# A change to a kernel

A Trainium2 kernel in raw Bass. Each change is traced through the code before it is run; then its result is given, and at the end why.

## The inputs

From the reference program:

~~~python
kernel_name = 'mk_hybrid_d1_jaxref_r8_bd9ab5'
~~~

The reference program's inputs, by name, type and shape:

~~~text
L0_attn_a_x: float32 [4, 1024, 256]
L0_attn_a_lora_start_indices: int32 [4]
L0_attn_a_Wq: float32 [256, 256]
L0_attn_a_Aq: float32 [4, 16, 256]
L0_attn_a_Bq: float32 [4, 256, 16]
L0_attn_a_Wk: float32 [256, 256]
L0_attn_a_Ak: float32 [4, 16, 256]
L0_attn_a_Bk: float32 [4, 256, 16]
L0_attn_a_Wv: float32 [256, 256]
L0_attn_a_Av: float32 [4, 16, 256]
L0_attn_a_Bv: float32 [4, 256, 16]
L0_attn_a_Wo: float32 [256, 256]
L0_attn_a_Ao: float32 [4, 16, 256]
L0_attn_a_Bo: float32 [4, 256, 16]
L0_attn_b_w_in: float32 [256, 1288]
L0_attn_b_conv_w: float32 [768, 4]
L0_attn_b_conv_b: float32 [768]
L0_attn_b_dt_bias: float32 [8]
L0_attn_b_A_log: float32 [8]
L0_attn_b_D: float32 [8]
L0_attn_b_norm_w: float32 [512]
L0_attn_b_w_out: float32 [512, 256]
L0_ffn_Wr: float32 [256, 4]
L0_ffn_br: float32 [4]
L0_ffn_Wg: float32 [4, 256, 1024]
L0_ffn_Wu: float32 [4, 256, 1024]
L0_ffn_Wd: float32 [4, 1024, 256]
~~~

## The kernel

This version passes the check below. Parts that the changes do not touch are left out, as marked.

~~~python
from contextlib import ExitStack
import numpy as np
import concourse.bass as bass
from concourse import mybir
F32 = mybir.dt.float32
F32R = mybir.dt.float32r
BF16 = mybir.dt.bfloat16
I32 = mybir.dt.int32
U32 = mybir.dt.uint32
ALU = mybir.AluOpType
ACT = mybir.ActivationFunctionType
AX = mybir.AxisListType.X
P = 128
BATCH, SEQ, D = 4, 1024, 256
DT = D // P
T = SEQ // P
NT = BATCH * T
# ... lines 18 to 21 left out
EXPERTS, FF = 4, 1024
# ... lines 23 to 25 left out
STATE, INNER, CONV, TAPS, MHEADS, HDIM = 128, 512, 768, 4, 8, 64
# ... lines 27 to 55 left out
    def __init__(self, eng, sem, base=0):
        self.eng, self.sem, self.base, self.n = eng, sem, base, 0
    def __call__(self, ins, wait=True):
# ... lines 59 to 62 left out
def row_stats(nc, step, tiles, stats, mean_var, var_eps, done):
    for t, x in enumerate(tiles):
        step(nc.vector.bn_stats(stats[:, t], x), wait=t + 1 == len(tiles))
    step(nc.vector.memset(var_eps, 0.0), wait=False)
# ... lines 67 to 74 left out
def attention(nc, X, C, A):
    HALF = T // 2
# ... lines 77 to 107 left out
        N = next(N for N in range(-1, UNITS * CORE) if issued_after(N) >= (p + 1) * NC)
# ... lines 109 to 112 left out
    LORA_AT, XT_AT, OUT_AT, QK_AT, V_AT, LORA_O_AT = (1, 4, 9), (6, 7, 12, 13), (15, 17, 19, 21), (3, 5, 7, 9), (3, 5, 7, 9), 13
# ... lines 114 to 156 left out
    with ExitStack() as held, ExitStack() as ctx:
        sems = Semaphores(nc, held)
        def sb(name, shape, dt=F32):
            return ctx.enter_context(nc.sbuf_tensor("a_" + name, shape, dt))
        def sem(name):
            return sems("a_" + name)
# ... lines 163 to 209 left out
        w_in, b_in, x_in, tables_in = sem("w_in"), sem("b_in"), [sem(f"x_in{b}") for b in range(BATCH)], sem("tables_in")
# ... lines 211 to 238 left out
        def keep(eng, blk, i):
# ... lines 240 to 243 left out
            for c, part in enumerate(((hi, hi, None, lo), (hi, lo, None, hi))[n]):
                if part is not None:
                    eng.dma_start(to[:, c], part).then_inc(scr_out[i % 2], 16)
        block = ctx.enter_context(nc.Block())
        @block.sync
        def _(sp):
            x = A["x"]
            for m, name in enumerate("qkvo"):
                sp.dma_start(w_nat[:, m], A["W" + name].rearrange("(t p) d -> p t d", p=P)).then_inc(w_in, 16)
# ... lines 253 to 291 left out
            def store_down(e):
                sp.wait_ge(wd_less, 4 * (e + 1))
                sp.dma_start(wd_rows[e, :, :, 1], wd_raw[e % 2].rearrange("p (t d) -> p t d", d=D)).then_inc(wd_out, 16)
# ... lines 295 to 372 left out
        def _(dve):
# ... lines 374 to 396 left out
            def norm(b, t):
# ... lines 398 to 403 left out
                nc.vector.tensor_scalar(xn[:, t % HALF], X[:, b * T + t], mean_var[:, b * T + t, 0:1],
                                        rstd[:, b * T + t:b * T + t + 1], ALU.subtract, ALU.mult).then_inc(xn_ready, 1)
# ... lines 406 to 432 left out
            def fold(p):
# ... lines 434 to 438 left out
                nc.vector.tensor_scalar(less[:, p % 2].rearrange("p (r t) -> p r t", r=2), at[:, :, :, 0], -1.0, None,
                                        ALU.mult).then_inc(less_ready, 1)
# ... lines 441 to 443 left out
            def turn_first(i):
                half = slice(i // 2 * 512, i // 2 * 512 + 512)
                dve.wait_ge(swap_in[i], 32)
                nc.vector.tensor_tensor(raw[:, i], raw[:, i], rope[:, 0, half], ALU.mult).then_inc(dve_step, 1)
# ... lines 448 to 506 left out
        def _(pool):
# ... lines 508 to 518 left out
            def rotate(blk, i, part):
                half = slice(i // 2 * 512, i // 2 * 512 + 512)
                base = (4 * (blk - 1) + i) * 2
                if part == 0:
                    pool.wait_ge(swap_in[i], 32 * (blk + 1))
                    nc.gpsimd.tensor_tensor(raw[:, i], raw[:, i], rope[:, 0, half], ALU.mult).then_inc(pool_step, 1)
# ... lines 525 to 530 left out
            def remainder(blk, i):
                pool.wait_ge(high_ready, 4 * blk + i + 1)
                hi, lo = parts(blk, i)
                nc.gpsimd.tensor_tensor(lo, raw[:, i], hi, ALU.subtract).then_inc(low_ready, 1)
# ... lines 535 to 553 left out
            def scale(B, c):
# ... lines 555 to 557 left out
                nc.gpsimd.tensor_tensor(out_t[:, k, c * 512:(c + 1) * 512], out_t[:, k, c * 512:(c + 1) * 512], den[:, c],
                                        ALU.mult).then_inc(normed, 1)
            def lower_down(e, k):
                pool.wait_ge(wd_rounded, 4 * e + k + 1)
                part = wd_raw[e % 2][:, 512 * k:512 * k + 512]
                high_part = wd_high[e % 2][k // 2][:, 512 * (k % 2):512 * (k % 2) + 512]
                nc.gpsimd.tensor_tensor(part.bitcast(F32R), part, high_part, ALU.subtract).then_inc(wd_less, 1)
# ... lines 565 to 582 left out
            ROPE_AT = {6: (0, 0), 7: (0, 1), 8: (0, 2), 9: (1, 0), 10: (1, 1), 11: (1, 2), 12: (2, 0), 13: (2, 1),
                       14: (2, 2), 15: (0, 3), 17: (1, 3), 19: (3, 0), 21: (3, 1), 23: (3, 2)}
            for U in range(UNITS):
                b, g = U // GROUPS, U % GROUPS
                more = b + 1 < BATCH
                for n in range(CORE):
                    if DIAG[n // 2]:
                        mask(U, n)
                    if g % 2 == 1 and more and n in ROPE_AT:
                        i, part = ROPE_AT[n]
# ... lines 593 to 619 left out
        def _(act):
            def evacuate(e):
# ... lines 622 to 624 left out
                if what == "xt":
                    if k >= 1 and i == 0:
                        act.wait_ge(piece_ps, max(PIECE_NO["qk", 2 * k - 1, 3], PIECE_NO["v", k - 1, 3]) + 1)
                    nc.scalar.copy(x_t[:, i % 2, i // 2 * 512:i // 2 * 512 + 512], bank).then_inc(piece_act, 1)
                elif what == "qk":
                    if k >= 1:
                        act.wait_ge(low_ready, 4 * (k - 1) + i + 1)
                    nc.scalar.copy(raw[:, i], bank).then_inc(piece_act, 1)
                elif what == "v":
# ... lines 634 to 638 left out
                    nc.scalar.copy(to, bank.rearrange("p (t h d) -> p t h d", t=2, h=HEADS)).then_inc(piece_act, 1)
                else:
                    if k >= 2:
                        act.wait_ge(rows_in[(k - 2) % BUFS], 32 * ((k - 2) // BUFS + 1))
                    nc.scalar.copy(less_t[:, k % 2].bitcast(F32R), bank[0:2 * T, 0:P]).then_inc(piece_act, 1)
            def round_high(blk, i):
# ... lines 645 to 649 left out
                nc.scalar.copy(parts(blk, i)[0].bitcast(F32R), raw[:, i]).then_inc(high_ready, 1)
            def take_sums(U, c):
# ... lines 652 to 655 left out
                nc.scalar.copy(acc[:, c], ps_a[:]).then_inc(acc_sb, 1)
# ... lines 657 to 665 left out
            def round_down(e, k):
# ... lines 667 to 669 left out
                nc.scalar.copy(high_part.bitcast(F32R), wd_raw[e % 2][:, 512 * k:512 * k + 512]).then_inc(wd_rounded, 1)
# ... lines 671 to 674 left out
            for m in range(4):
                act.wait_ge(wt_ps, m + 1)
                nc.scalar.copy(w_t[:, m], ps_e[:, m % HEAD_BANKS, :].rearrange("p (t d) -> p t d", t=DT)).then_inc(wt_sb, 1)
            act.dma_start(rope[:], A["rope"]).then_inc(rope_in, 16)
            for m in range(4):
                act.wait_ge(wt_ps, 5 + m)
                nc.scalar.copy(b_t[:, m], ps_e[0:64, (4 + m) % HEAD_BANKS, 0:D]).then_inc(wt_sb, 1)
# ... lines 682 to 715 left out
        def _(pe):
            ident = C["ident"]
            pe.wait_ge(w_in, 16 * 4)
# ... lines 719 to 752 left out
            def turn_x(b, i):
                bank = bank_of(("xt", b, i))
                d, half = i % 2, i // 2
                pe.wait_ge(xn_ready, b * T + half * HALF + HALF)
# ... lines 757 to 882 left out
def routed_ffn(nc, X, C, F, name):
# ... lines 884 to 888 left out
    with ExitStack() as held, ExitStack() as ctx:
        sems = Semaphores(nc, held)
        def sb(n, shape, dt=F32):
            return ctx.enter_context(nc.sbuf_tensor(name + n, shape, dt))
        def sem(n):
            return sems(name + n)
# ... lines 895 to 898 left out
        ps_y = ctx.enter_context(nc.psum_tensor(name + "ps_y", [P, 512], F32))
# ... lines 900 to 925 left out
        tiles = sb("tiles", [P, EXPERTS])
# ... lines 927 to 941 left out
        xn_t = later[:, 0:4096].rearrange("p (a g q) -> p a g q", a=DT, g=4)
# ... lines 943 to 958 left out
        w_in = [sem(f"w_in{e}") for e in range(EXPERTS)]
        sums_ps, sums_taken = sem("sums_ps"), sem("sums_taken")
        step_done, var_ready, rstd_ready = (sem(n) for n in ("step_done", "var_ready", "rstd_ready"))
        xt_ps, xt_sb, logits_ps, logits_sb, turned_ps, shifted, exp_ready = (
            sem(n) for n in ("xt_ps", "xt_sb", "logits_ps", "logits_sb", "turned_ps", "shifted", "exp_ready"))
# ... lines 964 to 985 left out
        def _(sp):
# ... lines 987 to 990 left out
            for e in range(EXPERTS):
                for k, w in enumerate(("Wg", "Wu")):
                    sp.dma_start(w_gu[:, e, :, k], F[w][e].rearrange("(t p) f -> p t f", p=P)).then_inc(w_in[e], 16)
# ... lines 994 to 1013 left out
        def _(dve):
# ... lines 1015 to 1019 left out
            step(nc.vector.tensor_copy(before_b[:], C["before"]))
# ... lines 1021 to 1028 left out
            def lower(n):
                e, d = PIECES[n]
                dve.wait_ge(hi_ready, n + 1)
                nc.vector.tensor_tensor(columns(e)[:, d].bitcast(F32R), columns(e)[:, d], w_hi[:, e, d].bitcast(F32),
                                        ALU.subtract).then_inc(lo_ready, 1)
# ... lines 1034 to 1038 left out
            nc.vector.tensor_copy(w_sums[:], ps_y[:, 0:EXPERTS]).then_inc(sums_taken, 1)
# ... lines 1040 to 1063 left out
            nc.vector.tensor_tensor(logits[:], logits[:], all_experts(best[:]), ALU.subtract).then_inc(shifted, 1)
# ... lines 1065 to 1099 left out
            step(nc.vector.tensor_tensor(at_slot[:, :, 1], at_slot[:, :, 0],
                                         C["tile_tokens"].unsqueeze(2).to_broadcast(wide), ALU.mult), wait=False)
            nc.vector.tensor_scalar(at_slot[:, :, 2], at_slot[:, :, 0], lanes[:, 0:1], None, ALU.mult).then_inc(slot_ready, 1)
# ... lines 1103 to 1143 left out
            def center(j):
# ... lines 1145 to 1147 left out
                nc.vector.tensor_scalar(xe_n[:, j % 2], xe[:, j % XE], xe_mv[:, j % 2, 0:1], xe_rs[:, j % 2:j % 2 + 1],
                                        ALU.subtract, ALU.mult).then_inc(xe_normed, 1)
            def take(j):
                dve.wait_ge(xe_ps, j + 1)
                nc.vector.tensor_copy(xe_hi[:], ps_x[:, 0:D]).then_inc(xe_sb, 1)
# ... lines 1153 to 1166 left out
            def result(j):
# ... lines 1168 to 1172 left out
                nc.vector.scalar_tensor_tensor(rows[:, j % 2], ps_y[:, D:2 * D], scale[:, j:j + 1], rows[:, j % 2],
                                               ALU.mult, ALU.add).then_inc(row_sb, 1)
# ... lines 1175 to 1244 left out
        def _(act):
            def raise_high(n):
                e, d = PIECES[n]
                act.wait_ge(w_in[e], 32)
                nc.scalar.copy(w_hi[:, e, d], columns(e)[:, d]).then_inc(hi_ready, 1)
            def turned(g):
# ... lines 1251 to 1253 left out
                nc.scalar.copy(xn_t[:, :, g % 4], (ps_g, ps_u)[g % 2][:]).then_inc(xt_sb, 1)
            def take_logits(h):
# ... lines 1256 to 1258 left out
                nc.scalar.copy(logits_t, ps_h[:, h]).then_inc(logits_sb, 1)
# ... lines 1260 to 1276 left out
            def activate(j):
# ... lines 1278 to 1280 left out
                nc.scalar.activation(gate, ps_g[:].rearrange("p b f -> p (b f)"), ACT.Silu).then_inc(gate_sb, 1)
            def hidden(j):
                act.wait_ge(ht_ps, j + 1)
                for c in range(2):
                    nc.scalar.copy(hid_hi[:, c * 512:(c + 1) * 512], ps_h[:, c]).then_inc(ht_hi, 1)
# ... lines 1286 to 1289 left out
        def _(pe):
            ident = C["ident"]
            def turn_group(g):
                if g >= 2:
                    pe.wait_ge(xt_sb, g - 1)
# ... lines 1295 to 1305 left out
            def route(h):
                pe.wait_ge(xt_sb, 4 * h + 4)
# ... lines 1308 to 1394 left out
            def down(j):
# ... lines 1396 to 1401 left out
                for f in range(FT):
                    if f % 4 == 0:
                        pe.wait_ge(ht_hi, 2 * j + f // 4 + 1)
                    nc.tensor.matmul(ps_y[:], hid_hi[:, f * P:(f + 1) * P], w[:, f], start=(f == 0), stop=False,
                                     skip_group_check=True)
                for f in range(FT):
                    if f % 4 == 0:
                        pe.wait_ge(ht_lo, 2 * j + f // 4 + 1)
                    last = nc.tensor.matmul(ps_y[:, 0:D], hid_lo[:, f * P:(f + 1) * P], w[:, f, 0:D], start=False,
# ... lines 1411 to 1421 left out
            for j in range(SLOTS):
                up(j, expert_of(j))
                if j == 0:
                    pe.wait_ge(weight_ready, 3)
                    find(1, ps_y, scale_ps)
# ... lines 1427 to 1433 left out
        sems.clear(name)
def mamba(nc, X, C, M):
    ZT = INNER // P
# ... lines 1437 to 1444 stand in the diff
        def sem(n):
            return C["sems"]("m_" + n)
# ... lines 1447 to 1454 stand in the diff
        dt_bias = sb("dt_bias", [P, MHEADS])
        a_neg = sb("a_neg", [P, 2, MHEADS])
        skip = sb("skip", [P, ZT])
        skip_m = sb("skip_m", [P, ZT, P])
# ... lines 1459 to 1462 left out
        xn = sb("xn", [P, T, D])
        xn_t = sb("xn_t", [P, DT, SEQ])
# ... lines 1465 to 1467 left out
        z_act = sb("z_act", [P, T, INNER])
        dtv = sb("dtv", [P, 6, T, MHEADS])
        dt = sb("dt", [P, T, MHEADS])
        dta = sb("dta", [P, T, MHEADS])
        acs = sb("acs", [P, 2, T, MHEADS])
        acs_t = sb("acs_t", [T * MHEADS, P])
        spread_acs = sb("spread_acs", [P, T, MHEADS, P])
        neg_acs = sb("neg_acs", [P, T, MHEADS])
        e_acs = sb("e_acs", [P, T, MHEADS])
        e_rest = sb("e_rest", [P, T, MHEADS])
        e_all = sb("e_all", [P, T, MHEADS])
        decay = sb("decay", [P, 2, MHEADS, P])
        mix = sb("mix", [P, 2, MHEADS, P])
        b_tok = sb("b_tok", [P, P])
        xdt = sb("xdt", [P, 2, MHEADS, HDIM])
# ... lines 1483 to 1489 stand in the diff
        rms = sb("rms", [P, 1])
        acs_d = nc.dram_tensor("m_acs_rows", (2, T, MHEADS, P), F32, kind="Internal").ap()
        loaded, fixed, step_done, act_fixed, stats_ready, rstd_ready, stats_step = (
            sem(n) for n in ("loaded", "fixed", "step_done", "act_fixed", "stats_ready", "rstd_ready", "stats_step"))
        xn_ready, xn_added, xt_ps, xt_sb, conv_ps, pre_ready, conv_ready, xbc_ready = (
            sem(n) for n in ("xn_ready", "xn_added", "xt_ps", "xt_sb", "conv_ps", "pre_ready", "conv_ready", "xbc_ready"))
        z_ps, z_ready, dt_ps, dt_used, dt_step, dt_exp, dta_ready, sums_ps, sums_ready, exps_ready = (
            sem(n) for n in ("z_ps", "z_ready", "dt_ps", "dt_used", "dt_step", "dt_exp", "dta_ready", "sums_ps",
# ... lines 1498 to 1500 left out
        turned_ps, gram_ps, b_ready, decay_ready, masked, mix_ready, xdt_ready, xds_ready = (
            sem(n) for n in ("turned_ps", "gram_ps", "b_ready", "decay_ready", "masked", "mix_ready", "xdt_ready",
                             "xds_ready"))
        diag_ps, off_ps, state_ps, state_ready, y_sum, y_ready, sq_ready, mean_ready, rms_ready = (
# ... lines 1505 to 1510 stand in the diff
            return v.rearrange("(a h) -> a h", a=1).to_broadcast([P, MHEADS])
        @block.sync
        def _(sp):
            sp.dma_start(w_in[:], M["w_in"].rearrange("(t p) e -> p t e", p=P)).then_inc(loaded, 16)
            sp.dma_start(a_neg[:, 0], spread(M["A_log"])).then_inc(loaded, 16)
            sp.dma_start(dt_bias[:], spread(M["dt_bias"])).then_inc(loaded, 16)
            with nc.allow_non_contiguous_dma(reason="a few hundred words of parameters"):
# ... lines 1518 to 1520 left out
                for k in range(2):
                    sp.dma_start(skip[k * HDIM:(k + 1) * HDIM, :],
                                 M["D"].rearrange("(a t two) -> two a t", a=1, two=2)[k].to_broadcast([HDIM, ZT])
                                 ).then_inc(loaded, 16)
            sp.dma_start(w_out[:], M["w_out"].rearrange("(t p) d -> p t d", p=P)).then_inc(loaded, 16)
            for b in range(BATCH):
# ... lines 1527 to 1534 left out
                for k in range(2):
                    sp.dma_start(
                        spread_acs[:, k * HALF:(k + 1) * HALF].rearrange("p t h l -> p (t h l)"),
                        acs_d[b % 2, k * HALF:(k + 1) * HALF].rearrange("(a t) h l -> a (t h l)", a=1).to_broadcast(
                            [P, HALF * MHEADS * P])).then_inc(acs_in[k], 16)
                if b >= 1:
                    sp.wait_ge(x_added, b * T)
# ... lines 1542 to 1544 left out
        def heads(v):
            return v.unsqueeze(2).to_broadcast([P, MHEADS, HDIM])
        def by_head(v):
            return v.rearrange("p (h f) -> p h f", h=MHEADS)
# ... lines 1549 to 1551 left out
        def _(dve):
            stat = Steps(dve, stats_step)
            def row_moments(b, tiles):
                if b >= 1:
                    dve.wait_ge(C["sems"](f"returned{b}"), 16)
                    for t in tiles:
                        stat(nc.vector.bn_stats(C["stats"][:, b * T + t], X[:, b * T + t]), wait=t == tiles[-1])
                for t in tiles:
                    stat(nc.vector.bn_aggr(mean_var[:, b * T + t], C["stats"][:, b * T + t]), wait=t == tiles[-1])
                some = slice(b * T + tiles[0], b * T + tiles[-1] + 1)
# ... lines 1562 to 1567 left out
            def norm(b, t):
                N = b * T + t
                dve.wait_ge(rstd_ready, b + 1)
                if b >= 1:
                    dve.wait_ge(xt_ps, 4 * (b - 1) + (2 if t < HALF else 4))
                    dve.wait_ge(xn_added, N - T + 1)
                nc.vector.tensor_scalar(xn[:, t], X[:, N], mean_var[:, N, 0:1], rstd[:, N:N + 1], ALU.subtract, ALU.mult
# ... lines 1575 to 1578 left out
            for k in range(ZT):
                step(nc.vector.tensor_scalar(w_out[:, k], w_out[:, k], norm_w[:, k:k + 1], None, ALU.mult))
                step(nc.vector.tensor_scalar(skip_m[:, k], C["ident"], skip[:, k:k + 1], None, ALU.mult))
            dve.wait_ge(act_fixed, 1)
            step(nc.vector.tensor_scalar(a_neg[:, 1], a_neg[:, 1], -1.0, None, ALU.mult))
            step = Steps(dve, step_done)
            def taps(b, n):
# ... lines 1586 to 1588 left out
                for k in (2, 1):
                    step(nc.vector.scalar_tensor_tensor(a, x[:, k:k + SEQ], conv_w[:, c, k:k + 1], a, ALU.mult, ALU.add))
                nc.vector.scalar_tensor_tensor(a, x[:, 0:SEQ], conv_w[:, c, 0:1], a, ALU.mult, ALU.add
                                               ).then_inc(conv_ready, 1)
# ... lines 1593 to 1599 stand in the diff
                nc.vector.scalar_tensor_tensor(flat(e), flat(v), -1.0, flat(v), ALU.mult, ALU.max).then_inc(dt_step, 1)
            def more_sizes(b):
                dve.wait_ge(dt_exp, b * 2 + 1)
# ... lines 1603 to 1605 left out
                step(nc.vector.tensor_tensor(r, e, r, ALU.subtract))
                step(nc.vector.reciprocal(q, u))
                step(nc.vector.tensor_tensor(r, r, q, ALU.mult))
# ... lines 1609 to 1611 left out
                nc.vector.tensor_tensor(dta[:], dt[:], a_neg[:, 1].unsqueeze(1).to_broadcast([P, T, MHEADS]), ALU.mult
                                        ).then_inc(dta_ready, 1)
            def sums(b):
# ... lines 1615 to 1617 left out
                    dve.wait_ge(decay_ready, 2 * T * b)
                nc.vector.tensor_copy(acs_t[:], ps_t[0:T * MHEADS, 0, 2 * T * MHEADS:2 * T * MHEADS + P]).then_inc(acs_sb, 1)
                two = ps_t[:, 0, 0:2 * T * MHEADS].rearrange("p (a t h) -> p a t h", a=2, t=T)
# ... lines 1621 to 1627 stand in the diff
                if N >= 2:
                    dve.wait_ge(xds_ready, N - 1)
                nc.vector.tensor_tensor(xdt[:, t % 2], by_head(ps_t[:, 0]), heads(dt[:, t]), ALU.mult
                                        ).then_inc(xdt_ready, 1)
            def mixes(b, t):
# ... lines 1633 to 1636 left out
                for k in range(2):
                    dve.wait_ge(decay_ready, 2 * N + k + 1)
                    some = slice(PER * k, PER * (k + 1))
                    nc.vector.tensor_tensor(mix[:, t % 2, some], decay[:, t % 2, some],
# ... lines 1641 to 1660 stand in the diff
                                        ).then_inc(mean_ready, 1)
            def last(N):
                dve.wait_ge(out_ps, N + 1)
                dve.wait_ge(rms_ready, N + 1)
# ... lines 1665 to 1670 stand in the diff
            step_sizes(0)
            for b in range(BATCH):
                more_sizes(b)
# ... lines 1674 to 1691 stand in the diff
                    middle(b, t)
                    if t >= 1:
# ... lines 1694 to 1699 stand in the diff
                    if t >= 2:
                        final_stats(b * T + t - 2)
# ... lines 1702 to 1711 stand in the diff
            dve.wait_ge(x_added, NT)
        @block.gpsimd
        def _(pool):
            def row_roots(b):
                pool.wait_ge(stats_ready, max(2 * b + 1, 1))
                some = slice(b * T, (b + 1) * T)
# ... lines 1718 to 1723 left out
            def mask(b, t):
                if t % HALF == 0:
                    pool.wait_ge(acs_in[t // HALF], 16 * (b + 1))
                nc.gpsimd.affine_select(spread_acs[:, t], spread_acs[:, t], [[0, MHEADS], [1, P]], ALU.is_ge, MASKED, base=0,
                                        channel_multiplier=-1).then_inc(masked, 1)
            def weigh(b, t):
                N = b * T + t
                pool.wait_ge(xdt_ready, N + 1)
                if t >= 1:
                    pool.wait_ge(state_ps, b * (T - 1) + t)
                nc.gpsimd.tensor_tensor(xds[:], xdt[:, t % 2], heads(e_rest[:, t]), ALU.mult).then_inc(xds_ready, 1)
            def gate(b, t):
                N = b * T + t
                pool.wait_ge(y_sum, N + 1)
                nc.gpsimd.tensor_tensor(y[:, t % 2], y[:, t % 2], by_head(z_act[:, t]), ALU.mult).then_inc(y_ready, 1)
            def root(N):
                pool.wait_ge(mean_ready, N + 1)
                if N >= 1:
                    pool.wait_ge(x_added, N)
# ... lines 1743 to 1745 left out
            for b in range(BATCH):
# ... lines 1747 to 1753 left out
                pool.wait_ge(z_ready, b * T + T)
# ... lines 1755 to 1765 left out
        def _(act):
            def turned_x(b, i):
# ... lines 1768 to 1771 left out
                nc.scalar.copy(xn_t[:, i % 2, i // 2 * 512:i // 2 * 512 + 512], ps_r[:, 1]).then_inc(xt_sb, 1)
# ... lines 1773 to 1778 left out
            def channels(b, n):
                c = ORDER[n]
                for k, bank in enumerate((ps_y, ps_o)):
# ... lines 1782 to 1785 left out
                    nc.scalar.copy(pre[:, n % 2, 3 + 512 * k:3 + 512 * (k + 1)], bank[:, 0])
                    nc.scalar.activation(conv[:, n % 2, 512 * k:512 * (k + 1)], bank[:, 0], ACT.Identity,
                                         scale=conv_w[:, c, 3:4], bias=conv_b[:, c:c + 1]).then_inc(pre_ready, 1)
            def channels_act(b, n):
                act.wait_ge(conv_ready, b * CT + n + 1)
# ... lines 1791 to 1799 stand in the diff
                                     ).then_inc(exps_ready, 1)
            def decays(b, t):
                N = b * T + t
                act.wait_ge(masked, N + 1)
                for k in range(2):
                    if N >= 2:
                        act.wait_ge(mix_ready, 2 * (N - 2) + k + 1)
                    for h in range(PER * k, PER * (k + 1)):
                        one = nc.scalar.activation(decay[:, t % 2, h], spread_acs[:, t, h], ACT.Exp,
                                                   bias=neg_acs[:, t, h:h + 1])
                    one.then_inc(decay_ready, 1)
            def keys(b, t):
                N = b * T + t
                act.wait_ge(turned_ps, N + 1)
                if N >= 1:
                    act.wait_ge(state_ps, b * (T - 1) + t)
                nc.scalar.copy(b_tok[:], ps_b[:, 0, P:2 * P]).then_inc(b_ready, 1)
# ... lines 1817 to 1820 left out
                nc.scalar.activation(square[:], y[:, N % 2].rearrange("p h f -> p (h f)"), ACT.Square,
                                     accum_out=sum_sq[:]).then_inc(sq_ready, 1)
            def turned(N):
# ... lines 1824 to 1830 stand in the diff
            nc.scalar.activation(a_neg[:, 1], a_neg[:, 0], ACT.Exp).then_inc(act_fixed, 1)
            sizes_exp(0)
            act.wait_ge(fixed, 2 + 2 * ZT + 1)
            for b in range(BATCH):
# ... lines 1835 to 1838 left out
                if b >= 1:
                    turned(b * T - 1)
                channels(b, 1)
# ... lines 1842 to 1856 stand in the diff
                        decays(b, t + 1)
                        keys(b, t + 1)
                    if t >= 1:
                        squares(b * T + t - 1)
# ... lines 1861 to 1867 stand in the diff
        @block.tensor
        def _(pe):
            ident = C["ident"]
            def turn_x(b, i):
                d, half = i % 2, i // 2
                pe.wait_ge(xn_ready, b * T + (half + 1) * HALF)
                if i >= 1:
                    pe.wait_ge(xt_sb, 4 * b + i)
                for t in range(HALF):
# ... lines 1877 to 1891 stand in the diff
                    if n == 0 and b >= 1:
                        pe.wait_ge(y_sum, b * T)
                    if n >= 1:
                        pe.wait_ge(pre_ready, 2 * (b * CT + n) + k - 1)
                    for d in range(DT):
                        one = nc.tensor.matmul(bank[:, 0], w_in[:, d, INNER + c * P:INNER + (c + 1) * P],
# ... lines 1898 to 1911 stand in the diff
                pe.wait_ge(dta_ready, b + 1)
                if b >= 1:
                    pe.wait_ge(xdt_ready, b * T)
                at = flat(dta[:])
                n = T * MHEADS
# ... lines 1917 to 1919 left out
            def tokens(b, t):
                N, s = b * T + t, slice(t * P, (t + 1) * P)
# ... lines 1922 to 1926 left out
                for k in range(ZT):
                    nc.tensor.transpose(ps_t[:, 0, k * P:(k + 1) * P], xbc[:, k, s], ident)
                nc.tensor.transpose(ps_b[:, 0, P:2 * P], xbc[:, 4, s], ident).then_inc(turned_ps, 1)
            def gram(b, t):
                N, s = b * T + t, slice(t * P, (t + 1) * P)
# ... lines 1932 to 1941 stand in the diff
                N = b * T + t
                pe.wait_ge(xds_ready, N + 1)
                nc.tensor.matmul(ps_s[:, 0], b_tok[:], xds[:].rearrange("p h f -> p (h f)"), start=True, stop=True
                                 ).then_inc(state_ps, 1)
            def skips(b, t):
                N, s = b * T + t, slice(t * P, (t + 1) * P)
                if N >= 1:
                    pe.wait_ge(y_sum, N)
                for k in range(ZT):
                    nc.tensor.matmul(ps_y[:, 0, k * P:(k + 1) * P], xbc[:, k, s], skip_m[:, k], start=(k == 0), stop=False,
                                     skip_group_check=True)
            def diagonal(b, t):
                N = b * T + t
                for h in range(MHEADS):
                    if h % PER == 0:
                        pe.wait_ge(mix_ready, 2 * N + h // PER + 1)
                    one = nc.tensor.matmul(ps_y[:, 0, h * HDIM:(h + 1) * HDIM], mix[:, t % 2, h], xdt[:, t % 2, h],
                                           start=False, stop=True, skip_group_check=True)
                one.then_inc(diag_ps, 1)
# ... lines 1961 to 1967 stand in the diff
                one.then_inc(yt_ps, 1)
            def output(N):
# ... lines 1970 to 1982 stand in the diff
                    channels(b, n)
                    if n == 0:
                        sums(b)
                        if b >= 1:
                            turn_y(b * T - 1)
                    if n == 1 and b >= 1:
                        output(b * T - 1)
# ... lines 1990 to 2005 stand in the diff
                    if t >= 1:
                        turn_y(N - 1)
                    if t + 1 < T:
                        off(b, t + 1)
                        gram(b, t + 1)
                    if t >= 1:
# ... lines 2012 to 2019 stand in the diff
    i = np.arange(P)
    inv = (10000.0 ** (-np.arange(0, DH, 2) / DH)).astype(np.float32)
# ... lines 2022 to 2038 left out
def program(nc, I, out, phases):
    with ExitStack() as ctx:
        with ExitStack() as under:
            hid = [under.enter_context(nc.sbuf_tensor("hidden_" + k, [P, FF], F32R)) for k in ("high", "less")]
        X = ctx.enter_context(nc.sbuf_tensor("x_res", [P, NT, D], F32))
# ... lines 2044 to 2093 left out
    I = {k: nc.dram_tensor(k, a.shape, mybir.dt.from_np(a.dtype), kind="ExternalInput").ap()
         for k, a in arrays.items()}
# ... lines 2096 to 2098 left out
~~~

## The check

Each version is built for the chip and then run in the instruction-level simulator with its race detector on. The run must end, and the outputs must be finite and agree with the reference within bounds. A version can fail by a data race, a semaphore race, a deadlock, NaN or inf, wrong values, a read of memory that it has not written, or a refusal by the build. The simulator fills memory that was never written with NaN and refuses most reads of bytes that still belong to an earlier tile.

## Change 1, to the kernel above

~~~diff
--- before.py
+++ after.py
@@ -1437,8 +1437,8 @@
     HALF = T // 2
     PER = MHEADS // 2
     ORDER = [4, 5, 0, 1, 2, 3]
-    Z_TILES = [(), (0,), (1, 2), (3, 4), (5,), (6, 7)]
-    XT_AT, DT_AT = (2, 3, 4, 5), 6
+    Z_TILES = [(), (0,), (1,), (2,), (3,), (4, 5, 6, 7)]
+    XT_AT, SIZES_AT = (2, 3, 4, 5), {4: (0, 1), 5: (2, 3), 6: (4, 5), 7: (6, 7)}
     with ExitStack() as ctx:
         def sb(n, shape, dt=F32):
             return ctx.enter_context(nc.sbuf_tensor("m_" + n, shape, dt))
@@ -1447,8 +1447,12 @@
         def ps(n, banks=1):
             return ctx.enter_context(nc.psum_tensor("m_ps_" + n, [P, banks, 512], F32))
         ps_r, ps_t, ps_b, ps_y, ps_o, ps_s, ps_z = ps("r", 2), ps("t"), ps("b"), ps("y"), ps("o"), ps("s"), ps("z")
+        z_banks = [ps_r[:, 0], ps_r[:, 1], ps_z[:, 0], ps_s[:, 0]]
+        sizes_ps = ps_b[:, 0, 2 * P:2 * P + T * MHEADS]
         w_in = sb("w_in", [P, DT, IN_PROJ])
         w_out = sb("w_out", [P, ZT, D])
+        w_out_hi = sb("w_out_hi", [P, ZT, D], F32R)
+        w_out_lo = sb("w_out_lo", [P, ZT, D], F32R)
         norm_w = sb("norm_w", [P, ZT])
         conv_w = sb("conv_w", [P, CT, TAPS])
         conv_b = sb("conv_b", [P, CT])
@@ -1483,7 +1487,8 @@
         xds = sb("xds", [P, MHEADS, HDIM])
         state = sb("state", [P, MHEADS, HDIM])
         y = sb("y", [P, 2, MHEADS, HDIM])
-        y_t = sb("y_t", [P, INNER])
+        y_hi = sb("y_hi", [P, INNER], F32R)
+        y_lo = sb("y_lo", [P, INNER], F32R)
         square = sb("square", [P, INNER])
         sum_sq = sb("sum_sq", [P, 1])
         mean_sq = sb("mean_sq", [P, 1])
@@ -1505,6 +1510,7 @@
             sem(n) for n in ("diag_ps", "off_ps", "state_ps", "state_ready", "y_sum", "y_ready", "sq_ready",
                              "mean_ready", "rms_ready"))
         yt_ps, yt_sb, out_ps, x_added, off_used = (sem(n) for n in ("yt_ps", "yt_sb", "out_ps", "x_added", "off_used"))
+        y_less, out_split = sem("y_less"), sem("out_split")
         block = ctx.enter_context(nc.Block())
         TILES = [(b, t) for b in range(BATCH) for t in range(T)]
         def spread(v):
@@ -1593,7 +1599,7 @@
             v, e, u, r, q = (dtv[:, k] for k in range(5))
             def step_sizes(b):
                 dve.wait_ge(dt_ps, b + 1)
-                nc.vector.tensor_tensor(v, ps_r[:, 1, 0:T * MHEADS].rearrange("p (t h) -> p t h", h=MHEADS),
+                nc.vector.tensor_tensor(v, sizes_ps.rearrange("p (t h) -> p t h", h=MHEADS),
                                         dt_bias[:].unsqueeze(1).to_broadcast([P, T, MHEADS]), ALU.add
                                         ).then_inc(dt_used, 1)
                 dve.wait_ge(dt_used, b + 1)
@@ -1621,7 +1627,6 @@
                 step(nc.vector.tensor_copy(acs[:, 0], two[:, 0]))
                 step(nc.vector.tensor_scalar(neg_acs[:], acs[:, 0], -1.0, None, ALU.mult))
                 nc.vector.tensor_tensor(acs[:, 1], two[:, 1], acs[:, 0], ALU.subtract).then_inc(sums_ready, 1)
-                nc.vector.memset(state[:], 0.0).then_inc(state_ready, 1)
             def inputs(b, t):
                 N = b * T + t
                 dve.wait_ge(turned_ps, N + 1)
@@ -1641,20 +1646,28 @@
                                             ps_b[:, 0, 0:P].unsqueeze(1).to_broadcast([P, PER, P]), ALU.mult
                                             ).then_inc(mix_ready, 1)
             def middle(b, t):
-                N = b * T + t
-                dve.wait_ge(off_ps, N + 1)
+                N, carried = b * T + t, b * (T - 1) + t
                 if N >= 2:
                     dve.wait_ge(yt_ps, N - 1)
                     dve.wait_ge(sq_ready, N - 1)
-                nc.vector.tensor_tensor(y[:, t % 2], by_head(ps_o[:, 0]), heads(e_acs[:, t]), ALU.mult
-                                        ).then_inc(off_used, 1)
+                if t >= 1:
+                    dve.wait_ge(off_ps, carried)
+                    nc.vector.tensor_tensor(y[:, t % 2], by_head(ps_o[:, 0]), heads(e_acs[:, t]), ALU.mult
+                                            ).then_inc(off_used, 1)
+                if 1 <= t < T - 1:
+                    step(nc.vector.tensor_tensor(state[:], state[:], heads(e_all[:, t]), ALU.mult))
                 if t + 1 < T:
-                    step(nc.vector.tensor_tensor(state[:], state[:], heads(e_all[:, t]), ALU.mult))
-                    dve.wait_ge(state_ps, b * (T - 1) + t + 1)
-                    nc.vector.tensor_tensor(state[:], state[:], by_head(ps_s[:, 0]), ALU.add).then_inc(state_ready, 1)
-                dve.wait_ge(off_used, N + 1)
+                    dve.wait_ge(state_ps, carried + 1)
+                    if t == 0:
+                        nc.vector.tensor_copy(state[:], by_head(ps_s[:, 0])).then_inc(state_ready, 1)
+                    else:
+                        nc.vector.tensor_tensor(state[:], state[:], by_head(ps_s[:, 0]), ALU.add).then_inc(state_ready, 1)
                 dve.wait_ge(diag_ps, N + 1)
-                nc.vector.tensor_tensor(y[:, t % 2], y[:, t % 2], by_head(ps_y[:, 0]), ALU.add).then_inc(y_sum, 1)
+                if t == 0:
+                    nc.vector.tensor_copy(y[:, t % 2], by_head(ps_y[:, 0])).then_inc(y_sum, 1)
+                else:
+                    dve.wait_ge(off_used, carried)
+                    nc.vector.tensor_tensor(y[:, t % 2], y[:, t % 2], by_head(ps_y[:, 0]), ALU.add).then_inc(y_sum, 1)
             def mean(N):
                 dve.wait_ge(sq_ready, N + 1)
                 nc.vector.tensor_scalar(mean_sq[:], sum_sq[:], 1.0 / INNER, LN_EPS, ALU.mult, ALU.add
@@ -1665,6 +1678,13 @@
                 dve.wait_ge(xn_added, N + 1)
                 nc.vector.scalar_tensor_tensor(X[:, N], ps_z[:, 0, 0:D], rms[:], X[:, N], ALU.mult, ALU.add
                                                ).then_inc(x_added, 1)
+            def remainder(N):
+                dve.wait_ge(yt_sb, N + 1)
+                nc.vector.tensor_tensor(y_lo[:], ps_r[:, 0], y_hi[:], ALU.subtract).then_inc(y_less, 1)
+            def split_out(k):
+                nc.vector.tensor_copy(w_out_hi[:, k], w_out[:, k]).then_inc(out_split, 1)
+                dve.wait_ge(out_split, 2 * k + 1)
+                nc.vector.tensor_tensor(w_out_lo[:, k], w_out[:, k], w_out_hi[:, k], ALU.subtract).then_inc(out_split, 1)
             def final_stats(N):
                 dve.wait_ge(x_added, N + 1)
                 stat(nc.vector.bn_stats(C["stats"][:, N], X[:, N]), wait=False)
@@ -1674,18 +1694,21 @@
                 if b >= 1:
                     mean(b * T - 1)
                 sums(b)
+                if b >= 1:
+                    remainder(b * T - 1)
                 taps(b, 0)
                 if b >= 1:
                     last(b * T - 1)
                 for n in range(1, CT):
                     taps(b, n)
+                    if b == 0 and n <= ZT:
+                        split_out(n - 1)
                     if b >= 1 and n == 1:
                         for t in (T - 2, T - 1):
                             final_stats((b - 1) * T + t)
                     if b + 1 < BATCH and n in (2, 3):
                         row_moments(b + 1, range((n - 2) * HALF, (n - 1) * HALF))
                 dve.wait_ge(exps_ready, b + 1)
-                dve.wait_ge(state_ready, b * T + 1)
                 inputs(b, 0)
                 mixes(b, 0)
                 for t in range(T):
@@ -1694,6 +1717,9 @@
                         mean(b * T + t - 1)
                     if t + 1 < T:
                         inputs(b, t + 1)
+                    if t >= 1:
+                        remainder(b * T + t - 1)
+                    if t + 1 < T:
                         mixes(b, t + 1)
                     if t >= 1:
                         last(b * T + t - 1)
@@ -1702,10 +1728,11 @@
                     if b + 1 < BATCH and t < HALF:
                         norm(b + 1, 2 * t)
                         norm(b + 1, 2 * t + 1)
-                    if b + 1 < BATCH and t == DT_AT + 1:
+                    if b + 1 < BATCH and t == T - 1:
                         step_sizes(b + 1)
             final_stats(NT - 2)
             mean(NT - 1)
+            remainder(NT - 1)
             last(NT - 1)
             final_stats(NT - 1)
             dve.wait_ge(stats_step, stat.n)
@@ -1791,9 +1818,11 @@
                 nc.scalar.activation(xbc[:, ORDER[n]], conv[:, n % 2], ACT.Silu).then_inc(xbc_ready, 1)
             def gates(b, t):
                 act.wait_ge(z_ps, b * T + t + 1)
-                nc.scalar.activation(z_act[:, t], ps_r[:, t % 2], ACT.Silu).then_inc(z_ready, 1)
+                nc.scalar.activation(z_act[:, t], z_banks[t % 4], ACT.Silu).then_inc(z_ready, 1)
             def exps(b):
                 act.wait_ge(sums_ready, b + 1)
+                if b >= 1:
+                    act.wait_ge(xds_ready, b * T)
                 nc.scalar.activation(e_acs[:], acs[:, 0], ACT.Exp)
                 nc.scalar.activation(e_rest[:], acs[:, 1], ACT.Exp)
                 nc.scalar.activation(flat(e_all[:]), ps_t[:, 0, T * MHEADS:2 * T * MHEADS], ACT.Exp
@@ -1824,7 +1853,7 @@
                 act.wait_ge(yt_ps, N + 1)
                 if N >= 1:
                     act.wait_ge(out_ps, N)
-                nc.scalar.copy(y_t[:], ps_r[:, 0]).then_inc(yt_sb, 1)
+                nc.scalar.copy(y_hi[:], ps_r[:, 0]).then_inc(yt_sb, 1)
             for i in range(4):
                 turned_x(0, i)
             act.wait_ge(loaded, 16 * 9)
@@ -1842,15 +1871,18 @@
                 for n in range(CT):
                     if n >= 2:
                         channels(b, n)
+                    if n >= 2:
+                        gates(b, n - 2)
                     if n >= 1:
                         channels_act(b, n - 1)
-                    for t in Z_TILES[n]:
-                        if t >= 1:
-                            gates(b, t - 1)
-                gates(b, T - 1)
+                    if n == 3:
+                        exps(b)
+                        decays(b, 0)
+                gates(b, 4)
+                gates(b, 5)
                 channels_act(b, CT - 1)
-                exps(b)
-                decays(b, 0)
+                gates(b, 6)
+                gates(b, 7)
                 keys(b, 0)
                 for t in range(T):
                     if t + 1 < T:
@@ -1861,7 +1893,7 @@
                         turned(b * T + t - 1)
                     if b + 1 < BATCH and t in XT_AT:
                         turned_x(b + 1, XT_AT.index(t))
-                    if b + 1 < BATCH and t == DT_AT + 1:
+                    if b + 1 < BATCH and t == T - 1:
                         sizes_exp(b + 1)
             squares(NT - 1)
             turned(NT - 1)
@@ -1877,15 +1909,18 @@
                     one = nc.tensor.transpose(ps_r[:, 1, t * P:(t + 1) * P], xn[:, half * HALF + t, d * P:(d + 1) * P],
                                               ident)
                 one.then_inc(xt_ps, 1)
-            def sizes(b):
-                pe.wait_ge(xt_sb, 4 * b + 4)
+            def sizes(b, tiles):
+                pe.wait_ge(xt_sb, 4 * b + (2 if tiles[-1] < HALF else 4))
                 if b == 0:
                     pe.wait_ge(loaded, 16 * 9)
-                for t in range(T):
+                else:
+                    pe.wait_ge(dt_used, b)
+                for t in tiles:
                     for d in range(DT):
-                        one = nc.tensor.matmul(ps_r[:, 1, t * MHEADS:(t + 1) * MHEADS], xn_t[:, d, t * P:(t + 1) * P],
+                        one = nc.tensor.matmul(sizes_ps[:, t * MHEADS:(t + 1) * MHEADS], xn_t[:, d, t * P:(t + 1) * P],
                                                w_in[:, d, INNER + CONV:], start=(d == 0), stop=(d == DT - 1))
-                one.then_inc(dt_ps, 1)
+                if tiles[-1] == T - 1:
+                    one.then_inc(dt_ps, 1)
             def channels(b, n):
                 c = ORDER[n]
                 for k, bank in enumerate((ps_y, ps_o)):
@@ -1898,14 +1933,18 @@
                                                xn_t[:, d, 512 * k:512 * (k + 1)], start=(d == 0), stop=(d == DT - 1))
                     one.then_inc(conv_ps, 1)
             def gates(b, t):
-                if t >= 2:
-                    pe.wait_ge(z_ready, b * T + t - 1)
+                if t >= 4:
+                    pe.wait_ge(z_ready, b * T + t - 3)
                 if t == 0 and b >= 1:
-                    pe.wait_ge(yt_sb, b * T)
+                    pe.wait_ge(y_less, b * T)
                 if t == 1:
-                    pe.wait_ge(dt_used, b + 1)
+                    pe.wait_ge(xt_sb, 4 * b + 4)
+                if t == 2 and b >= 1:
+                    pe.wait_ge(x_added, b * T)
+                if t == 3 and b >= 1:
+                    pe.wait_ge(state_ready, b * (T - 1))
                 for d in range(DT):
-                    one = nc.tensor.matmul(ps_r[:, t % 2], xn_t[:, d, t * P:(t + 1) * P], w_in[:, d, 0:INNER],
+                    one = nc.tensor.matmul(z_banks[t % 4], xn_t[:, d, t * P:(t + 1) * P], w_in[:, d, 0:INNER],
                                            start=(d == 0), stop=(d == DT - 1))
                 one.then_inc(z_ps, 1)
             def sums(b):
@@ -1932,10 +1971,10 @@
                 pe.wait_ge(b_ready, N + 1)
                 nc.tensor.matmul(ps_b[:, 0, 0:P], xbc[:, 4, s], xbc[:, 5, s], start=True, stop=True).then_inc(gram_ps, 1)
             def off(b, t):
-                N, s = b * T + t, slice(t * P, (t + 1) * P)
-                if N >= 1:
-                    pe.wait_ge(off_used, N)
-                pe.wait_ge(state_ready, N + 1)
+                s, carried = slice(t * P, (t + 1) * P), b * (T - 1) + t
+                if carried >= 2:
+                    pe.wait_ge(off_used, carried - 1)
+                pe.wait_ge(state_ready, carried)
                 nc.tensor.matmul(ps_o[:, 0], xbc[:, 5, s], state[:].rearrange("p h f -> p (h f)"), start=True, stop=True
                                  ).then_inc(off_ps, 1)
             def add_state(b, t):
@@ -1961,7 +2000,7 @@
             def turn_y(N):
                 pe.wait_ge(y_ready, N + 1)
                 if N >= 1:
-                    pe.wait_ge(yt_sb, N)
+                    pe.wait_ge(y_less, N)
                 at = y[:, N % 2].rearrange("p h f -> p (h f)")
                 for k in range(ZT):
                     one = nc.tensor.transpose(ps_r[:, 0, k * P:(k + 1) * P], at[:, k * P:(k + 1) * P], ident)
@@ -1970,13 +2009,18 @@
                 pe.wait_ge(yt_sb, N + 1)
                 if N >= 1:
                     pe.wait_ge(x_added, N)
-                for k in range(ZT):
-                    one = nc.tensor.matmul(ps_z[:, 0, 0:D], y_t[:, k * P:(k + 1) * P], w_out[:, k], start=(k == 0),
-                                           stop=(k == ZT - 1))
+                if N == 0:
+                    pe.wait_ge(out_split, 2 * ZT)
+                for n, (part, w) in enumerate(((y_hi, w_out_hi), (y_hi, w_out_lo), (y_lo, w_out_hi))):
+                    if n == 2:
+                        pe.wait_ge(y_less, N + 1)
+                    for k in range(ZT):
+                        one = nc.tensor.matmul(ps_z[:, 0, 0:D], part[:, k * P:(k + 1) * P], w[:, k],
+                                               start=(n == k == 0), stop=(n == 2 and k == ZT - 1))
                 one.then_inc(out_ps, 1)
             for i in range(4):
                 turn_x(0, i)
-            sizes(0)
+            sizes(0, range(T))
             pe.wait_ge(fixed, 2 + 2 * ZT + 1)
             for b in range(BATCH):
                 for n in range(CT):
@@ -1990,16 +2034,17 @@
                     for t in Z_TILES[n]:
                         gates(b, t)
                 pe.wait_ge(exps_ready, b + 1)
-                pe.wait_ge(z_ready, b * T + T)
                 pe.wait_ge(xbc_ready, b * CT + CT)
                 tokens(b, 0)
+                skips(b, 0)
                 gram(b, 0)
-                off(b, 0)
+                pe.wait_ge(z_ready, b * T + T)
                 for t in range(T):
                     N = b * T + t
                     if t + 1 < T:
                         add_state(b, t)
-                    skips(b, t)
+                    if t >= 1:
+                        skips(b, t)
                     diagonal(b, t)
                     if t + 1 < T:
                         tokens(b, t + 1)
@@ -2012,8 +2057,8 @@
                         output(N - 1)
                     if b + 1 < BATCH and t in XT_AT:
                         turn_x(b + 1, XT_AT.index(t))
-                    if b + 1 < BATCH and t == DT_AT:
-                        sizes(b + 1)
+                    if b + 1 < BATCH and t in SIZES_AT:
+                        sizes(b + 1, SIZES_AT[t])
             turn_y(NT - 1)
             output(NT - 1)
 def constants():
~~~

### Trace

1. Hunks in order.
- Z_TILES regrouped; SIZES_AT replaces DT_AT.
- `z_banks` = ps_r0, ps_r1, ps_z, ps_s; `sizes_ps` = ps_b columns 256:320; new `w_out_hi`, `w_out_lo`.
- `y_t` becomes `y_hi`, `y_lo` (F32R); new semaphores `y_less`, `out_split`.
- `step_sizes` reads `sizes_ps`.
- DVE `sums`: state memset and its `state_ready` increment removed.
- `middle`: t = 0 copies; `off_ps`, `off_used`, `state_ps` counted by `carried`.
- New `remainder`, `split_out`, and their calls; a `state_ready` wait removed; `step_sizes(b+1)` stays at t = 7.
- ACT `gates` reads `z_banks`; `exps` gains `act.wait_ge(xds_ready, b * T)`; `turned` writes `y_hi`; ACT order changed; `sizes_exp` stays at t = 7.
- PE `sizes` split into tile pairs; `gates`, `off`, `turn_y`, `output` waits changed; `off(b, 0)` removed, `skips(b, 0)` moved up, `z_ready` wait moved down.

2. State counts. With the memset gone, `state_ready` rises once per t = 0..6: 7 per batch. `off(b, t)` runs for t = 1..7, so `off_ps` and `off_used` also rise 7 per batch. off(0,1): carried 1, waits `state_ready` 1, given by the copy in middle(0,0). off(1,1): carried 8, waits `state_ready` 8 (middle(1,0)) and `off_used` 7 (middle(0,7)). off(3,7): carried 28, `state_ready` 28, from middle(3,6). middle(1,0) waits `state_ps` 8, the eighth `add_state`. Can the copy into `state` in middle(1,0) overtake the read by off(0,7)? middle(0,7) waited `off_ps` 7 earlier on DVE, which closes it. `state` is now first written by the t = 0 copy, before off(b,1) reads it.

3. The new wait in `exps(b)`. It asks `xds_ready` >= 8 for b = 1, 16 for b = 2, 24 for b = 3. The only printed increment is in `weigh`: `.then_inc(xds_ready, 1)`. Is `weigh` called 7 or 8 times a batch? The Pool loop (lines 1755 to 1765) is left out, so the count comes from unchanged waits.
- `add_state`: `N = b * T + t`, `pe.wait_ge(xds_ready, N + 1)`. For (1,0) this is 9. At 7 per batch, weigh(1,0) would bring the count to 8 only; weigh(1,1) waits `state_ps` at `1*7 + 1` = 8, which add_state(1,0) itself gives. The passing code would hang, so 7 is impossible.
- `inputs`: `dve.wait_ge(xds_ready, N - 1)` uses the same N numbering.
- weigh(b,7) waits `state_ps` 7b+7, which add_state(b,6) gives, so an eighth call is satisfiable.
The count is 8 per batch, and `b * T` names weigh(b-1,7), the last reader of `e_rest`. Its own waits need only inputs(b-1,7) and add_state(b-1,6), neither behind `exps(b)`. No hang arises here.

4. `exps(b)` and `decays(b, 0)` now sit at n = 3 on ACT. `sums_ready` b+1 comes from DVE `sums(b)`, ahead of all taps. DVE readers of `e_acs` and `e_all` (middle(b-1,·)) precede `sums(b)` in the DVE stream. `decays(b,0)` waits `masked` 8b+1 and `mix_ready` 2(N-2)+k+1. Does mask(b,0) come before `pool.wait_ge(z_ready, b * T + T)`? If after, ACT would stop before gates 2..7 and hang. Lines 1747 to 1753 hold the answer and are left out.

5. z banks, PE against ACT. PE order: ch0; ch1, z0; ch2, z1; ch3, z2; ch4, z3; ch5, z4..z7. ACT: ch2, g0; ch3, g1; ch4, g2; ch5, g3; g4..g7. z4 waits `z_ready` 8b+1 (g0), z7 waits 8b+4 (g3): each reuse of a bank follows its Silu read. PE ch(n) waits `pre_ready` of ACT ch(n-1), and ACT g(n-2) needs a z issued after PE ch(n-1), so no cycle forms.
- z0 into ps_r0: `y_less` 8b is remainder(8b-1), itself after `yt_sb`. DVE issues it before `taps(b, 0)`; turn_y(8b-1) is at PE n = 0.
- z1 into ps_r1: `xt_sb` 4b+4, the last `turned_x` read.
- z2 into ps_z: `x_added` 8b, from last(8b-1), after output(8b-1) at n = 1.
- z3 into ps_s: `state_ready` 7b, the add of middle(b-1,6).
Going back to scan use: `pe.wait_ge(z_ready, b * T + T)` precedes add_state(b,0), turn_y, output and turn_x. `tokens`, `skips`, `gram` ahead of it touch ps_t, ps_b, ps_y only.

6. `skips(b, 0)` earlier writes ps_y. The last ACT read of ps_y is in channels(b,5); `xbc_ready` 6b+6, waited just above, follows it through taps. Its `start=True` clears the bank's bits, and nothing else writes ps_y before diagonal(b,0).

7. ps_r0 readers. ACT copies to `y_hi` and increments `yt_sb`; DVE `remainder` waits `yt_sb` N+1, so the two reads of the bank are serial. turn_y(N+1) waits `y_less` N+1. `y_lo` rewrite: remainder(N) follows turned(N), which waits `out_ps` N. output(N) waits `y_less` N+1 at n == 2; remainder(N) precedes `mixes` on DVE and needs only turned(N). For N = 31, `remainder(NT - 1)` is called before `last`.

8. Split weights. `split_out` runs for k = 0..3, two increments each, 8 = `2 * ZT`. DVE writing F32R tiles directly already occurs in `nc.vector.tensor_copy(xe_hi[:], ...)` only if that tile is F32R, which is not printed. `remainder` has one PSUM tensor input, within the limit that the Trainium skill, PSUM — Partial Sum Buffer, sets. SBUF grows 4 + 4 + 2 KiB a partition; the total cannot be formed.

9. `sizes_ps` shares the one bank ps_b with gram (0:128) and the key transpose (128:256). The same PSUM page states that two engines on one bank and quadrant collide even at disjoint columns.
- PE sizes(b+1) at t = 4, 5, 6 comes after `gram(b, t + 1)`. DVE `mixes(b, t+1)` reads `ps_b[:, 0, 0:P]` once gram is done. What orders the two? PE then runs `output(N - 1)`, waiting `y_less` N and `x_added` N-1. For t = 4, b = 0: remainder(3) is issued before mixes(0,5), and `x_added` 3 is last(2), from the previous trip. `sizes` waits only `xt_sb` and `dt_used` b. None of these follows mixes(0,5), so the sizes matmuls and that read are unordered in one bank.
- At t = 7 all mixes are done (diagonal waits `mix_ready`), and `step_sizes(b+1)` waits `dt_ps`.
- Batch 0: tokens(0,0) follows `exps_ready`, hence `step_sizes(0)`.
- Each tile's two matmuls run back to back, `start=True` at d = 0 and stop at d = 1, with no other start in the bank between them, so cleared bits lose no partial sum.
- `xt_sb` 4b+2 for tiles 0..3 is met by turned_x at t = 2, 3; 4b+4 by t = 5, before t = 6.

10. Weighing. The counts in steps 2, 3, 5 and 7 close. The Pool order in step 4 is unseen and carries no verdict. Step 9 leaves a TensorE write and a DVE read of bank ps_b with no semaphore between them, present in the printed lines on every schedule, first at b = 0, t = 4. The bytes are disjoint, so the result depends on the detector tracking banks; the check names bank conflicts. The forecast is a data race on ps_b, with a pass as the main alternative.

Verdict before the run: it fails with a data race (chance of passing: 38 in 100).

### Result

The version failed with a data race.

~~~text
PsumBankConflict: PSUM bank conflict (core 0): PE WRITE(m_ps_b) and the earlier DVE READ(m_ps_b) both use PSUM bank 3, partitions 0-31, and nothing orders them: the earlier instruction is DVE instruction #2210 and engine PE is only synchronized with DVE instructions through #2208.
Prior Instruction I-19303 : DVE TensorTensor wait:S[m_decay_ready]>=12 out=[dt.float32@m_mix_set+1536:[[2048, 128], [1, 512]]] in=[dt.float32@m_decay_set+1536:[[2048, 128], [1, 512]], dt.float32@m_ps_b_set:[[512, 128], [0, 4], [1, 128]]] op=AluOpType.mult  update:S[m_mix_ready]++1
Current Instruction I-22218 :  PE Matmult wait:S[m_dt_used]>=1 out=[dt.float32@m_ps_b_set+256:[[512, 128], [1, 8]]] in=[dt.float32@m_w_in_set+1280:[[2576, 128], [1, 8]], dt.float32@m_xn_t_set:[[2048, 128], [1, 128]]] start_tensor_calc=True stop_tensor_calc=False tile_size=(128, 128) tile_position=(0, 0) 
~~~

## Trying a fix

Step 9 found it. `S[m_decay_ready]>=12` marks DVE #2210 as the second half of `mixes(0, 5)`; PE's `S[m_dt_used]>=1`, writing `m_ps_b_set+256`, is `sizes(1, (0, 1))`. With `sizes_ps` kept in ps_b, the repair makes PE await both halves, `mix_ready` 12 at t = 4, and likewise the matching counts at t = 5 and 6.

~~~diff
--- before.py
+++ after.py
@@ -2059,4 +2059,6 @@
                         turn_x(b + 1, XT_AT.index(t))
                     if b + 1 < BATCH and t in SIZES_AT:
+                        if t + 1 < T:
+                            pe.wait_ge(mix_ready, 2 * (N + 2))
                         sizes(b + 1, SIZES_AT[t])
             turn_y(NT - 1)
~~~

At t = 4 the wait asks for 12, the second increment of `mixes(0, 5)`. Its `gram` is already issued, and DVE reaches it before `last(N - 1)`, so no cycle forms. At t = 7 `diagonal` has already waited for every mix. `gram` waits `b_ready`, which closes the ACT read. The other bank handovers close on recount; values from the F32R split and later batches remain the risk, so a pass is likely. Chance of passing: 85 in 100.

The patched version passed the check.

The pass bears out that the order of `mixes(b, t + 1)` before `sizes` was the only one that the check missed; the patched version was not run on a chip. The patch cures the fault: each half reads `ps_b[:, 0, 0:P]`, so waiting for both is needed. It gives up the overlap of those reads with the `sizes` matmuls at t = 4, 5 and 6, and keeps the split and the new place of `sizes_ps`. The printed lines show no other place to mend.

## Why change 1 failed

The rule comes from the Trainium skill, PSUM — Partial Sum Buffer: two engines that access one bank and quadrant at the same time collide even at disjoint columns, giving status 1004 and wrong reads. A chip would be harmed whenever the two overlap (not run). Before the change `sizes` wrote `ps_r[:, 1]`, a bank that `mixes` does not read; `xt_sb` ordered the write after the last `turned_x` read, and `dt_used` kept gate 1 off the bank until `step_sizes` had read it.

The trace in hindsight. Step 9 decided it, and the run agrees with it. One claim in step 10 is false: the check as printed lists data races but does not name bank conflicts.

Step 3 inferred 8 `weigh` calls a batch from unchanged waits, the Pool loop being left out. Step 4 left the place of `mask` open, and step 8 the F32R writes and the space. The patch does not touch those lines, and the patched version builds and finishes in the simulator with outputs within bounds. The first result also settles step 10's doubt: the detector reports a PSUM bank conflict even where the bytes are disjoint.

To carry over. When a change moves a matmul output into free columns of a PSUM bank already in use, list every ScalarE and VectorE access, read or write, to that bank in the quadrants that the output covers. For each trip of the loop, find the wait, or the chain of waits, that orders it with the new write, since disjoint columns give no protection.
